# A change to a kernel

A Trainium2 kernel in raw Bass. Each change is traced through the code before it is run; then its result is given, and at the end why.

## The inputs

From the reference program:

~~~python
kernel_name = 'mk_conv_attn_hybrid_d2_conv_nchw128_r4_58730a'
~~~

The reference program's inputs, by name, type and shape:

~~~text
x: float32 [8, 32, 16, 16]
L0_conv_w_dw: float32 [16, 1, 5, 5]
L0_conv_ln_w: float32 [16]
L0_conv_w_off: float32 [3, 16]
L0_conv_wq: float32 [32, 32]
L0_conv_wk: float32 [32, 32]
L0_conv_wv: float32 [32, 32]
L0_conv_wo: float32 [32, 32]
L0_conv_rpe: float32 [4, 31, 31]
L1_ffn_gate_w: float32 [16, 32]
L1_ffn_gate_b: float32 [16]
L1_ffn_weight1: float32 [16, 33, 128]
L1_ffn_weight2: float32 [16, 129, 32]
~~~

## The kernel

This version passes the check below. Parts that the changes do not touch are left out, as marked.

~~~python
from contextlib import ExitStack
import numpy as np
import concourse.bass as bass
from concourse import mybir
F32 = mybir.dt.float32
BF16 = mybir.dt.bfloat16
U32 = mybir.dt.uint32
ALU = mybir.AluOpType
ACT = mybir.ActivationFunctionType
AX = mybir.AxisListType
P = 128
B, C = 8, 32
IMG = 16
M = IMG * IMG
NHALF = M // P
G = 2
GC = C // G
HG = 2
DH = C // (G * HG)
KS, STRIDE, PAD = 5, 4, 2
PADIMG = IMG + 2 * PAD
NK = IMG // STRIDE
N = NK * NK
RPE = 2 * IMG - 1
RPAD = RPE + 1
MAXSHIFT = 4
WIN = IMG + 1 + MAXSHIFT
NE, HID = 16, 128
E4 = P // C
EQ = NE // E4
TOPK = 8
NT = 2
B4 = B // NT
EPS = 1e-5
BUSY = {
# ... lines 36 to 39 left out
QK_SCALE = float(DH) ** -0.5
OFFSET = 1.0 / NK * 0.5 * (IMG - 1)
SCORE_BOUND = float(C)
TAKEN = -3e38
SQRT_SET, LN_EXP_SET, GELU_SET = 3, 6, 10
SHUT = 2.0 ** 40
def columns(*widths):
    places, at = {}, 0
    for name, width in widths:
        places[name] = (at, at + width)
        at += width
    return places, at
CONST_COLS, NCONST = columns(
# ... lines 53 to 57 left out
CONST_CUTS = (0, CONST_COLS["ident"][0], CONST_COLS["same_b4"][0], CONST_COLS["shut"][0], NCONST)
WEIGHT_COLS, NWEIGHT = columns(
    ("wq", G * C), ("dw", KS * KS), ("ln_w", 1), ("w_off", 3), ("wkvo", 3 * G * C), ("rpe", G * HG * RPAD),
    ("gate_w", NE), ("gate_b", 1), ("bias1", NE), ("bias2", C))
WEIGHT_CUT = WEIGHT_COLS["wkvo"][0]
def table_columns():
    half = 0.5 * (IMG - 1)
    at = half * ((0.5 / IMG * 2 - 1) - ((np.arange(NK) + 0.5) / NK * 2 - 1)) + IMG - 1
    least = np.floor(at - OFFSET).astype(int)
    assert (np.floor(at + OFFSET) - least).max() <= MAXSHIFT
    return least.tolist(), at - least
def shape_constants():
    c = np.zeros((P, NCONST), np.float32)
    def put(name, a):
        lo, hi = CONST_COLS[name]
        c[:, lo:hi] = np.broadcast_to(np.asarray(a, np.float64).reshape(len(a), -1), (P, hi - lo))
# ... lines 74 to 85 left out
    ref_y, ref_x = np.repeat(ref, NK), np.tile(ref, NK)
# ... lines 87 to 100 left out
def build(nc, x_in, consts_in, weights_in, w1_in, w2_in, out):
    with ExitStack() as ctx:
        def sb(name, shape, dt=F32):
            return ctx.enter_context(nc.sbuf_tensor(name, shape, dt))
        def sem(name):
            return ctx.enter_context(nc.semaphore(name))
        ps = ctx.enter_context(nc.psum_tensor("ps", [P, 8 * 512], F32))
        def bank(n, cols=512):
            return ps[:, 512 * n:512 * n + cols]
# ... lines 110 to 114 left out
        def const(name):
            lo, hi = CONST_COLS[name]
            return cst[:, lo:hi]
        def weight(name):
            lo, hi = WEIGHT_COLS[name]
            return wts[:, lo:hi]
        ident, same_b = const("ident"), const("same_b")
# ... lines 122 to 187 left out
        ln_c = sb("ln_c", [P, 2, NHALF, B, C])
        ln_sq = sb("ln_sq", [P, NHALF, B, C + 1])
        ln_ss = sb("ln_ss", [P, 2, NHALF, B])
        ln_log = sb("ln_log", [P, 2, NHALF, B])
        ln_rstd = sb("ln_rstd", [P, 2, NHALF, B])
        c_scaled = sb("c_scaled", [P, NHALF, B, C])
        u_sq = sb("u_sq", [P, NHALF, B, C + 1])
        t1 = sb("t1", [P, NHALF, B, C])
        t1_t = sb("t1_t", [P, NT, M])
        e_tok = sb("e_tok", [P, B, NHALF, M])
        e_sum = sb("e_sum", [P, B, NHALF])
        e_rec = sb("e_rec", [P, B, NHALF])
        ot = sb("ot", [P, NT, M])
        o_n = sb("o_n", [P, NHALF, B, C])
        t2 = sb("t2", [P, NHALF, B, C])
        t2_t = sb("t2_t", [P, NT, M])
        logits = sb("logits", [P, M])
        g_low = sb("g_low", [P, 1])
        g_exp = sb("g_exp", [P, M])
        g_sum = sb("g_sum", [P, 1])
        g_rec = sb("g_rec", [P, 1])
# ... lines 209 to 213 left out
        picked_t = sb("picked_t", [P, NHALF, P])
        pooled = sb("pooled", [P, EQ, E4, B])
        hidden_blk = sb("hidden_blk", [P, EQ, E4, E4, B])
        out2_blk = sb("out2_blk", [P, B, C])
        y_sb = sb("y_sb", [P, NT, M])
        xnt_ps = bank(0).rearrange("p (h g c) -> p h g c", h=NHALF, g=G)
        off_ps = [bank(n, G * B * N) for n in (0, 1, 4)]
        row_ps = [ps[:, 1024 * g:1024 * g + 1024].rearrange("p (r c) -> p r c", c=RPAD) for g in range(G)]
        pt_ps = ps[:, 0:1024].rearrange("p (h g t m) -> p h g t m", h=NHALF, g=G, t=NT)
        t1t_ps = [bank(t, M) for t in range(NT)]
        ot_ps = [bank(t, M) for t in range(NT)]
        y_ps = [bank(t, M) for t in range(NT)]
        qpad_ps = [bank(2 + g, PADIMG * PADIMG).rearrange("p (y x) -> p y x", y=PADIMG) for g in range(G)]
        q_ps = [qpad_ps[g][:, PAD:PAD + IMG, PAD:PAD + IMG] for g in range(G)]
        att_ps = [bank(2 + h, B * C) for h in range(NHALF)]
        t2t_ps = [bank(n, M) for n in (2, 7)]
        g_ps = bank(3, M)
        xs_ps = bank(4, G * P).rearrange("p (g n) -> p g n", g=G)
        kv_ps = [bank(n, G * P).rearrange("p (g n) -> p g n", g=G) for n in (5, 4)]
# ... lines 233 to 235 left out
        pickt_ps = [bank(n, P) for n in (4, 3)]
        recrow_ps = bank(2, P)[0:C]
        out2_ps = bank(7, C)
        pool_ps = bank(5, P)[0:C]
        cen_ps = bank(6, G * N)
        var_ps = bank(7, G * N)
        tx_ps = ps[:, 7 * 512 + 64:7 * 512 + 64 + G]
        lg_ps = ps[:, 3072:4096].rearrange("p (h g t k j) -> p h g t k j", h=NHALF, g=G, t=NT, k=HG)
        hid_ps = bank(6, P).rearrange("p (q e b) -> p q e b", q=EQ, e=E4)
        s_banks = [(2, 3), (6, 7), (2, 3), (4, 5)]
        first_banks = [(2, 3), (4, 5)]
        def banks(pair, cols):
            return ps[:, 512 * pair[0]:512 * pair[0] + 1024].rearrange("p (b q) -> p b q", b=2)[:, :, 0:cols]
        x_loaded = [sem(f"x_loaded{g}") for g in range(G)]
        const_loaded = [sem(f"const_loaded{n}") for n in range(4)]
        weights_loaded = [sem(f"weights_loaded{n}") for n in range(2)]
        w1_loaded, w2_loaded = sem("w1_loaded"), sem("w2_loaded")
        stored = sem("stored")
        dve_step, pool_step, act_step = sem("dve_step"), sem("pool_step"), sem("act_step")
        gn_var_ready, gn_std_ready, xn_ready = sem("gn_var_ready"), sem("gn_std_ready"), sem("xn_ready")
# ... lines 256 to 276 left out
        hat_smp_ready = sem("hat_smp_ready")
        part_ready = [sem(f"part_ready{g}") for g in range(G)]
        logits_done, d_sub_ready = sem("logits_done"), sem("d_sub_ready")
        d_exp_ready, d_rec_ready = sem("d_exp_ready"), sem("d_rec_ready")
        d_prob_ready = [sem(f"d_prob_ready{h}") for h in range(NHALF)]
        prob_turned, prob_copied, att_done = sem("prob_turned"), sem("prob_copied"), sem("att_done")
        ln_c_ready, ln_sq_ready, ln_ss_ready, ln_log_ready, ln_rstd_ready = (
            sem("ln_c_ready"), sem("ln_sq_ready"), sem("ln_ss_ready"), sem("ln_log_ready"), sem("ln_rstd_ready"))
        t1_ready, t1_turned = sem("t1_ready"), sem("t1_turned")
        t1_copied = [sem(f"t1_copied{t}") for t in range(NT)]
        scores_done, exp_ready, e_sum_ready = sem("scores_done"), sem("exp_ready"), sem("e_sum_ready")
        c_scaled_ready, e_rec_ready = sem("c_scaled_ready"), sem("e_rec_ready")
        ot_done, ot_copied, o_turned, x2_ready = sem("ot_done"), sem("ot_copied"), sem("o_turned"), sem("x2_ready")
        t2_ready, t2_turned, g_done = sem("t2_ready"), sem("t2_turned"), sem("g_done")
        t2_copied = [sem(f"t2_copied{t}") for t in range(NT)]
        logits_copied, g_low_ready, g_exp_ready = sem("logits_copied"), sem("g_low_ready"), sem("g_exp_ready")
        chosen_ready, picked_turned, picked_copied = sem("chosen_ready"), sem("picked_turned"), sem("picked_copied")
        g_rec_ready, rec_spread = sem("g_rec_ready"), sem("rec_spread")
        pooled_done, pooled_ready, hidden_done = sem("pooled_done"), sem("pooled_ready"), sem("hidden_done")
# ... lines 296 to 298 left out
        def conv_view(g, i):
            rows = qpad_ps[g][:, STRIDE * i:STRIDE * i + KS, :]
            return bass.AP(tensor=rows.tensor, offset=rows.offset,
                           ap=[list(rows.ap[0]), [STRIDE, NK], [PADIMG, KS], [1, KS]])
        def hidden_diagonal():
            first = hidden_blk[:, :, 0, 0, :]
            return bass.AP(tensor=first.tensor, offset=first.offset,
                           ap=[list(first.ap[0]), [E4 * E4 * B, EQ], [E4 * B + B, E4], [1, B]])
        block = ctx.enter_context(nc.Block())
        def tap(engine, product, g, window, shift, weights, x0=0):
            return engine.tensor_tensor(
                product[:, g, :, :, x0:], window[:, :, x0 + shift:IMG + shift].rearrange("p (y h) x -> p h y x", h=HG),
                weights[:, g, x0:].unsqueeze(1).unsqueeze(1).to_broadcast([P, HG, IMG, IMG - x0]), ALU.mult)
        def by_denominator(engine, h):
            return engine.tensor_tensor(d_prob[:, h], d_exp[:, h], d_rec[:, h].unsqueeze(2).to_broadcast([P, 32, N]),
                                        ALU.mult)
        def scale_by_sum(engine, t):
            batches = slice(B4 * t, B4 * t + B4)
            return engine.tensor_tensor(
                c_scaled[:, :, batches], ln_c[:, 0, :, batches],
                e_sum[:, batches].rearrange("p b h -> p h b").unsqueeze(3).to_broadcast([P, NHALF, B4, C]), ALU.mult)
        @block.sync
        def _(sp):
            def load_const(n):
                cols = slice(CONST_CUTS[n], CONST_CUTS[n + 1])
                sp.dma_start(cst[:, cols], consts_in[:, cols]).then_inc(const_loaded[n], 16)
# ... lines 325 to 331 left out
            for t in range(NT):
                for b in range(B4):
                    sp.dma_start(x_nat[C * b:C * b + C, t, :],
                                 x_in[:, GC * (B4 * t + b):GC * (B4 * t + b) + GC, :]).then_inc(x_nat_loaded, 16)
            sp.wait_ge(y_ready, 1)
            sp.dma_start(out[0], y_sb[:, 0, :]).then_inc(stored, 16)
            sp.wait_ge(stored, 32)
        @block.gpsimd
        def _(pool):
            steps = [0]
            def link(ins):
                steps[0] += 1
                ins.then_inc(pool_step, 1)
                pool.wait_ge(pool_step, steps[0])
            nc.gpsimd.memset(ln_sq[:, :, :, C:C + 1], EPS).then_inc(eps_set, 1)
            nc.gpsimd.memset(left[:, :, :, :, 0:1], 0.0).then_inc(left_edge_zeroed, 1)
            nc.gpsimd.memset(pooled[:, :, :, :], 0.0).then_inc(pooled_zeroed, 1)
            nc.gpsimd.memset(hidden_blk[:, :, :, :, :], 0.0).then_inc(hidden_zeroed, 1)
            def blocks(dst, src, n_groups, width):
                return nc.gpsimd.tensor_tensor(
                    dst, src.unsqueeze(2).to_broadcast([P, n_groups, B, width]),
                    same_b.unsqueeze(1).unsqueeze(3).to_broadcast([P, n_groups, B, width]), ALU.mult)
            pool.wait_ge(weights_loaded[0], 16)
            pool.wait_ge(const_loaded[0], 16)
            blocks(wblk[:, 0, 1], wq[:, 1].rearrange("p (g o) -> p g o", g=G), G, GC).then_inc(wq_ready, 1)
            pool.wait_ge(weights_loaded[1], 16)
            pool.wait_ge(const_loaded[2], 16)
            same_b4 = const("same_b4").rearrange("p (t b) -> p t b", t=NT)
            rpe = weight("rpe").rearrange("p (g k) -> p g k", g=G)
            nc.gpsimd.tensor_tensor(
                rpe_blk[:, :, :, :], rpe.unsqueeze(2).to_broadcast([P, G, 4, HG * RPAD]),
                const("minus_b4").unsqueeze(1).unsqueeze(3).to_broadcast([P, G, 4, HG * RPAD]),
                ALU.mult).then_inc(rpe_blk_ready, 1)
            link(nc.gpsimd.tensor_scalar(wk_s[:, :, :], wkvo[:, 0], QK_SCALE, None, ALU.mult))
            for g in range(G):
                blocks(wblk[:, 1, g], wk_s[:, g].rearrange("p (g o) -> p g o", g=G), G, GC).then_inc(wkvo_ready, 1)
                blocks(wblk[:, 2, g], wkvo[:, 1, g].rearrange("p (g o) -> p g o", g=G), G, GC).then_inc(wkvo_ready, 1)
            pool.wait_ge(const_loaded[1], 16)
            nc.gpsimd.tensor_copy(back_to_n[:, :].rearrange("p (r x) -> p x r", x=NK),
                                  ident.rearrange("p (x r) -> p x r", x=NK)).then_inc(back_to_n_ready, 1)
            pool.wait_ge(off_n_ready, 1)
            for g in range(G):
                blocks(woblk[:, g].unsqueeze(1), wkvo[:, 2, g].unsqueeze(1), 1, C).then_inc(wkvo_ready, 1)
            nc.gpsimd.tensor_tensor(
                gate_blk[:, :, :, :], weight("gate_w").unsqueeze(1).unsqueeze(3).to_broadcast([P, NT, NE, B]),
                same_b4.unsqueeze(2).to_broadcast([P, NT, NE, B]), ALU.mult).then_inc(gate_blk_ready, 1)
            pool.wait_ge(txh_ready, 1)
            link(nc.gpsimd.tensor_scalar(tx[:, :], txh[:, :], -OFFSET, const("ref_x"), ALU.mult, ALU.add))
            for g in range(G):
                last = nc.gpsimd.tensor_scalar(over[:, g, :], const("steps"), tx[:, g:g + 1], None, ALU.is_le)
            link(last)
            link(nc.gpsimd.tensor_tensor(odd_over[:, :], over[:, :, 0], over[:, :, 1], ALU.subtract))
            nc.gpsimd.tensor_tensor(odd[:, :], odd_over[:, :], over[:, :, 2], ALU.add).then_inc(masks_ready, 1)
            link(nc.gpsimd.tensor_tensor(pairs[:, :, :], over[:, :, 0::2], over[:, :, 1::2], ALU.add))
            link(nc.gpsimd.tensor_tensor(whole[:, :], pairs[:, :, 0], pairs[:, :, 1], ALU.add))
# ... lines 387 to 390 left out
            link(nc.gpsimd.tensor_scalar(tap_prev[:, :, :], dist[:, :, :], -1.0, 0.0, ALU.mult, ALU.max))
            pool.wait_ge(hat_smp_ready, 1)
            for h in range(NHALF):
                nc.gpsimd.tensor_tensor(w_smp[:, h], hat_smp[:, h], hat_smp[:, 2], ALU.mult).then_inc(w_smp_ready, 1)
            link(nc.gpsimd.tensor_tensor(tap_both[:, :, :], tap_next[:, :, :], tap_prev[:, :, :], ALU.add))
            nc.gpsimd.tensor_scalar(tap_here[:, :, :], tap_both[:, :, :], -1.0, 1.0, ALU.mult,
                                    ALU.add).then_inc(taps_ready, 1)
            pool.wait_ge(win_copied, 1)
            pool.wait_ge(taps_ready, 1)
            tap(nc.gpsimd, left, 0, win, -1, tap_prev, 1).then_inc(part_ready[0], 1)
            tap(nc.gpsimd, right, 0, win, 1, tap_next).then_inc(part_ready[0], 1)
            tap(nc.gpsimd, here, 0, win, 0, tap_here).then_inc(part_ready[0], 1)
            pool.wait_ge(wo_c_ready, 1)
            for g in range(G):
                blocks(woblk_c[:, g].unsqueeze(1), wo_c[:, g].unsqueeze(1), 1, C).then_inc(wkvo_ready, 1)
            pool.wait_ge(d_rec_ready, 1)
            by_denominator(nc.gpsimd, 0).then_inc(d_prob_ready[0], 1)
            pool.wait_ge(ln_c_ready, NHALF)
            pool.wait_ge(e_sum_ready, NHALF + 1)
            scale_by_sum(nc.gpsimd, 0).then_inc(c_scaled_ready, 1)
            pool.wait_ge(e_rec_ready, 1)
            for h in range(NHALF):
                last = nc.gpsimd.tensor_tensor(
                    o_n[:, h], ln_c[:, 1, h],
                    e_rec[:, :, h].unsqueeze(2).to_broadcast([P, B, C]), ALU.mult)
            link(last)
            for h in range(NHALF):
                nc.gpsimd.tensor_tensor(x2[:, h], o_n[:, h], ln_c[:, 0, h], ALU.subtract).then_inc(x2_ready, 1)
        @block.scalar
        def _(act):
            act.dma_start(x_sb[:, 1, :], x_in[1]).then_inc(x_loaded[1], 16)
            act.dma_start(wts[:, 0:WEIGHT_CUT], weights_in[:, 0:WEIGHT_CUT]).then_inc(weights_loaded[0], 16)
            def load_table(functions):
                nc.scalar.add_instruction(mybir.InstLoadActFuncSet(
                    name=nc.get_next_instruction_name(), act_func_set_id=functions, ins=[], outs=[]))
# ... lines 426 to 430 left out
            def copy_q(g):
                act.wait_ge(off_ready, g + 1)
                nc.scalar.activation(q_sb[:, g].rearrange("p (y x) -> p y x", y=IMG), q_ps[g],
                                     ACT.Copy).then_inc(q_copied, 1)
            act.wait_ge(xn_turned, 1)
            nc.scalar.activation(xn_tok[:, :, :, :], xnt_ps, ACT.Copy, scale=0.5).then_inc(xn_tok_copied, 1)
            copy_q(0)
            act.wait_ge(centered, 1)
            nc.scalar.activation(off_sq[:, :], cen_ps, ACT.Square).then_inc(squared, 1)
            act.wait_ge(var_done, 1)
            nc.scalar.activation(off_std[:, :], var_ps, ACT.Sqrt, bias=const("eps")).then_inc(off_std_ready, 1)
# ... lines 442 to 450 left out
            def distance(a, k, axis, place):
                act.wait_ge(points_ready, axis + 1)
                return nc.scalar.activation(a[:, k], points[:, axis], ACT.Abs, bias=const(place)[:, k:k + 1],
                                            scale=-1.0)
            for k in range(4):
                distance(a_rel, k, 0, "at_row").then_inc(a_rel_ready, 1)
            for k in range(3):
                distance(a_smp, k, 0 if k < NHALF else 1, "at_pixel").then_inc(a_smp_ready, 1)
            act.wait_ge(a_smp_ready, 3)
            nc.scalar.activation(hat_smp[:, :, :], a_smp[:, :, :], ACT.Relu, bias=1.0, scale=-1.0).then_inc(
                hat_smp_ready, 1)
            act.wait_ge(off_done, 4)
            nc.scalar.activation(half_tanh[:, :], off_ps[2], ACT.Tanh, scale=0.5).then_inc(half_tanh_ready, 1)
            load_table(LN_EXP_SET)
            act.wait_ge(shifts_done, 1)
            nc.scalar.activation(win[:, :, :], row_ps[0][:, :, 0:IMG + 1], ACT.Copy).then_inc(win_copied, 1)
            def copy_heads(w, ready):
                for hh in range(HG):
                    nc.scalar.activation(kv[:, w, :, :, hh], kv_ps[w].rearrange("p g (t j) -> p g t j", t=NT), ACT.Copy,
                                         scale=const("head")[:, hh:hh + 1]).then_inc(ready, 1)
            act.wait_ge(k_done, 1)
            copy_heads(0, k_ready)
# ... lines 473 to 476 left out
            act.wait_ge(d_sub_ready, 2)
            nc.scalar.activation(d_exp[:, 1], d_sub[:, 1], ACT.Exp).then_inc(d_exp_ready, 1)
            act.wait_ge(vo_done, 1)
            nc.scalar.activation(vo_c[:, :, :, :], voc_ps, ACT.Copy).then_inc(vo_copied, 1)
            for h in range(NHALF):
                act.wait_ge(prob_turned, h + 1)
                nc.scalar.activation(prob_t[:, h], pt_ps[:, h], ACT.Copy).then_inc(prob_copied, 1)
            act.wait_ge(vo_done, 2)
            nc.scalar.activation(vo[:, :, :, :], vo_ps, ACT.Copy).then_inc(vo_copied, 1)
            for h in range(NHALF):
                act.wait_ge(att_done, h + 1)
                centred = att_ps[h].rearrange("p (b c) -> p b c", b=B)
                nc.scalar.activation(ln_sq[:, h, :, 0:C], centred, ACT.Square,
                                     scale=float(C) ** -0.5).then_inc(ln_sq_ready, 1)
                nc.scalar.activation(ln_c[:, 0, h], centred, ACT.Copy).then_inc(ln_c_ready, 1)
            def inverse_root(k, h):
                act.wait_ge(ln_ss_ready, NHALF * k + h + 1)
                nc.scalar.activation(ln_log[:, k, h], ln_ss[:, k, h], ACT.Ln).then_inc(ln_log_ready, 1)
                act.wait_ge(ln_log_ready, NHALF * k + h + 1)
                nc.scalar.activation(ln_rstd[:, k, h], ln_log[:, k, h], ACT.Exp, scale=-0.5).then_inc(ln_rstd_ready, 1)
            for h in range(NHALF):
                inverse_root(0, h)
            act.wait_ge(t1_turned, 1)
            nc.scalar.activation(t1_t[:, 0], t1t_ps[0], ACT.Copy).then_inc(t1_copied[0], 1)
            def exponent(dst, scores):
                return nc.scalar.activation(dst, scores, ACT.Exp, bias=const("bound"))
            for h in range(NHALF):
                act.wait_ge(scores_done, h + 1)
                exponent(e_tok[:, 0:2, h], banks(first_banks[h], M)).then_inc(exp_ready, 1)
            for n in range(1, B // 2):
                act.wait_ge(scores_done, NHALF + n)
                exponent(e_tok[:, 2 * n:2 * n + 2].rearrange("p b h q -> p b (h q)"),
                         banks(s_banks[n], 512)).then_inc(exp_ready, 1)
            for t in range(NT):
                act.wait_ge(ot_done, t + 1)
                nc.scalar.activation(ot[:, t], ot_ps[t], ACT.Copy).then_inc(ot_copied, 1)
            for h in range(NHALF):
                act.wait_ge(ln_c_ready, NHALF + h + 1)
                nc.scalar.activation(u_sq[:, h, :, 0:C], ln_c[:, 1, h], ACT.Square,
                                     scale=float(C) ** -0.5).then_inc(ln_sq_ready, 1)
            for h in range(NHALF):
                inverse_root(1, h)
            act.wait_ge(t2_turned, 1)
            nc.scalar.activation(t2_t[:, 0], t2t_ps[0], ACT.Copy).then_inc(t2_copied[0], 1)
            act.wait_ge(g_done, 1)
            nc.scalar.activation(logits[:, :], g_ps, ACT.Copy).then_inc(logits_copied, 1)
            act.wait_ge(g_low_ready, 1)
            nc.scalar.activation(g_exp[:, :], logits[:, :], ACT.Exp, bias=g_low[:, 0:1],
# ... lines 525 to 529 left out
            act.wait_ge(y_done, 2)
            nc.scalar.activation(y_sb[:, 1, :], y_ps[1], ACT.Copy).then_inc(act_step, 1)
            act.wait_ge(act_step, 1)
            act.dma_start(out[1], y_sb[:, 1, :]).then_inc(stored, 16)
        @block.tensor
        def _(pe):
            mm = nc.tensor.matmul
            def nx_rows(nx):
                return slice(nx * P // NK, (nx + 1) * P // NK)
            def keep_busy(wait, n_bank):
                for _ in range(BUSY[wait]):
                    mm(bank(n_bank, P), zeros[:, :], zeros[:, :], start=True, stop=True)
# ... lines 542 to 557 left out
            pe.wait_ge(off_ready, G)
            mm(cen_ps, const("center"), off[:, :], start=True, stop=True).then_inc(centered, 1)
            pe.wait_ge(squared, 1)
            mm(var_ps, const("avg"), off_sq[:, :], start=True, stop=True).then_inc(var_done, 1)
            pe.wait_ge(const_loaded[3], 16)
            mm(off_ps[2].rearrange("p (g b n) -> p g b n", g=G, b=B), const("shut"),
# ... lines 564 to 568 left out
            def offset(j, start=True):
                return mm(off_ps[j], weight("w_off")[:, j:j + 1].to_broadcast([P, P]), cols, start=start, stop=True)
# ... lines 571 to 600 left out
            def project(w):
                for g in range(G):
                    for gi in range(G):
                        last = mm(kv_ps[w][:, g], wblk[:, 1 + w, gi, g].rearrange("p b o -> p (b o)"), xs[:, gi],
                                  start=(gi == 0), stop=(gi == G - 1))
                return last
            def turn_on(part, g, h, start=False):
                for hh in range(HG):
                    last = mm(lg_ps[:, h, g, :, hh], part[:, g, hh, 8 * h:8 * h + 8].rearrange("p y x -> p (y x)"),
                              back_to_n[:, :].rearrange("p (t j) -> p t j", t=NT), start=(start and hh == 0),
                              stop=True, is_transpose=True, skip_group_check=True)
                return last
# ... lines 613 to 662 left out
            for h in range(NHALF):
                pe.wait_ge(prob_copied, h + 1)
                for t in range(NT):
                    for g in range(G):
                        last = mm(att_ps[h][:, P * t:P * t + P], prob_t[:, h, g, t], vo_c[:, g, t],
                                  start=False, stop=(g == G - 1), skip_group_check=True)
                last.then_inc(att_done, 1)
            t1_rows = t1[:, :, :, :].rearrange("p h b c -> p h (b c)")
            keep_busy("t1_ready", 6)
            pe.wait_ge(t1_ready, NHALF)
            for t in range(NT):
                for h in range(NHALF):
                    last = nc.tensor.transpose(t1t_ps[t][:, h * P:(h + 1) * P], t1_rows[:, h, P * t:P * t + P], ident)
                last.then_inc(t1_turned, 1)
            def score_pair(n, h):
                for k in range(2):
                    last = mm(bank(s_banks[n][k])[:, M * h:M * h + M],
                              t1_t[C * ((2 * n + k) % B4):C * ((2 * n + k) % B4) + C, n // 2, h * P:(h + 1) * P],
                              t1_t[C * ((2 * n + k) % B4):C * ((2 * n + k) % B4) + C, n // 2, :],
                              start=(h == 0), stop=True, skip_group_check=True)
                return last
            def score_first(h):
                for k in range(2):
                    last = mm(bank(first_banks[h][k], M), t1_t[C * k:C * k + C, 0, h * P:(h + 1) * P],
                              t1_t[C * k:C * k + C, 0, :], start=True, stop=True, skip_group_check=True)
                return last
            def attend(b, h):
                rows = slice(C * (b % B4), C * (b % B4) + C)
                return mm(ot_ps[b // B4][rows], t1[:, h, b], e_tok[:, b, h], start=(h == 0), stop=(h == NHALF - 1))
            def turn_back(t):
                pe.wait_ge(ot_copied, t + 1)
                for h in range(NHALF):
                    last = nc.tensor.transpose(bank(4 + h)[:, t * P:(t + 1) * P], ot[:, t, h * P:(h + 1) * P], ident)
                last.then_inc(o_turned, 1)
            keep_busy("t1_copied", 6)
            pe.wait_ge(ln_c_ready, NHALF)
            pe.wait_ge(vo_copied, 2)
            pe.wait_ge(t1_copied[0], 1)
            score_first(0).then_inc(scores_done, 1)
            pe.wait_ge(t1_copied[1], 1)
            score_pair(1, 0)
            score_first(1).then_inc(scores_done, 1)
            score_pair(1, 1).then_inc(scores_done, 1)
            pe.wait_ge(exp_ready, NHALF)
            score_pair(2, 0)
            score_pair(3, 0)
            score_pair(2, 1).then_inc(scores_done, 1)
            score_pair(3, 1).then_inc(scores_done, 1)
            pe.wait_ge(exp_ready, NHALF + 1)
            for h in range(NHALF):
                for b in range(B4):
                    last = attend(b, h)
            last.then_inc(ot_done, 1)
            for n in (2, 3):
                pe.wait_ge(exp_ready, NHALF + n)
                for h in range(NHALF):
                    for b in (2 * n, 2 * n + 1):
                        last = attend(b, h)
            last.then_inc(ot_done, 1)
            turn_back(0)
            turn_back(1)
            for t in range(NT):
                for g in range(G):
                    mm(y_ps[t].rearrange("p (h m) -> p h m", h=NHALF), vo[:, g, t], prob_t[:, :, g, t],
                       start=(g == 0), stop=False, skip_group_check=True)
            keep_busy("t2_ready", 6)
            t2_rows = t2[:, :, :, :].rearrange("p h b c -> p h (b c)")
# ... lines 730 to 747 left out
            for h in range(NHALF):
                pe.wait_ge(chosen_ready, h + 1)
                nc.tensor.transpose(pickt_ps[h], chosen[:, h * P:(h + 1) * P], ident).then_inc(picked_turned, 1)
            pe.wait_ge(g_rec_ready, 1)
            mm(recrow_ps, g_rec[:, 0:1].to_broadcast([P, C]), ident, start=True, stop=True).then_inc(rec_spread, 1)
            for h in range(NHALF):
                pe.wait_ge(picked_copied, h + 1)
# ... lines 755 to 788 left out
        def _(dve):
            steps = [0]
            def link(ins):
                steps[0] += 1
                ins.then_inc(dve_step, 1)
                dve.wait_ge(dve_step, steps[0])
# ... lines 795 to 833 left out
            stt(out=wo_c[:, :, :], in0=wo_sum[:, :].unsqueeze(2).to_broadcast([P, G, C]), scalar=-1.0 / C,
                in1=wkvo[:, 2], op0=ALU.mult, op1=ALU.add).then_inc(wo_c_ready, 1)
            for axis in range(2):
                dve.wait_ge(tanh_ready, axis + 1)
                stt(out=points[:, axis].rearrange("p (q n) -> p q n", n=N),
                    in0=th[:, axis].rearrange("p (q n) -> p q n", n=N), scalar=OFFSET,
                    in1=const("points")[:, axis * N:(axis + 1) * N].unsqueeze(1).to_broadcast([P, G * B, N]),
                    op0=ALU.mult, op1=ALU.add).then_inc(points_ready, 1)
            for k in range(4):
                dve.wait_ge(a_rel_ready, k + 1)
                ts(minus_hat_rel[:, k], a_rel[:, k], -1.0, 0.0, ALU.add, ALU.min).then_inc(hat_rel_ready, 1)
            def shifted(g, width, mask, by):
                return nc.vector.copy_predicated(
                    row_ps[g][:, :, 0:width], mask.bitcast(U32).unsqueeze(2).to_broadcast([P, IMG * HG, width]),
                    row_ps[g][:, :, by:by + width])
# ... lines 849 to 858 left out
            stt(out=xs[:, :, :].rearrange("p g n -> p (g n)"), in0=half_tanh[:, :], scalar=1.0,
                in1=xs_ps.rearrange("p g n -> p (g n)"), op0=ALU.add, op1=ALU.mult).then_inc(xs_ready, 1)
            shifted(1, IMG + 1, odd[:, 1:2], 1).then_inc(shifts_done, 1)
            dve.wait_ge(shifts_done, 2)
            dve.wait_ge(taps_ready, 1)
            dve.wait_ge(left_edge_zeroed, 1)
            tap(nc.vector, left, 1, row_ps[1], -1, tap_prev, 1).then_inc(part_ready[1], 1)
            tap(nc.vector, right, 1, row_ps[1], 1, tap_next).then_inc(part_ready[1], 1)
            tap(nc.vector, here, 1, row_ps[1], 0, tap_here).then_inc(part_ready[1], 1)
            lg_rows = [lg_ps[:, h].rearrange("p g t k (b n) -> p (g t k b) n", n=N) for h in range(NHALF)]
            for h in range(NHALF):
# ... lines 870 to 873 left out
            for h in range(NHALF):
                dve.wait_ge(d_exp_ready, h + 1)
                link(reduce(d_sum[:, h], d_exp[:, h], AX.X, ALU.add))
                if h == 0:
                    nc.vector.reciprocal(d_rec[:, h], d_sum[:, h]).then_inc(d_rec_ready, 1)
                else:
                    link(nc.vector.reciprocal(d_rec[:, h], d_sum[:, h]))
                    by_denominator(nc.vector, h).then_inc(d_prob_ready[h], 1)
            def by_token(a):
                return a.unsqueeze(2).to_broadcast([P, B, C])
            dve.wait_ge(eps_set, 1)
            for h in range(NHALF):
                dve.wait_ge(ln_sq_ready, h + 1)
                reduce(ln_ss[:, 0, h], ln_sq[:, h], AX.X, ALU.add).then_inc(ln_ss_ready, 1)
            for h in range(NHALF):
                dve.wait_ge(ln_rstd_ready, h + 1)
                dve.wait_ge(ln_c_ready, h + 1)
                tt(t1[:, h], ln_c[:, 0, h], by_token(ln_rstd[:, 0, h]), ALU.mult).then_inc(t1_ready, 1)
            dve.wait_ge(t1_turned, 2)
            nc.vector.tensor_copy(t1_t[:, 1], t1t_ps[1]).then_inc(t1_copied[1], 1)
            for h in range(NHALF):
                dve.wait_ge(exp_ready, h + 1)
                reduce(e_sum[:, 0:2, h], e_tok[:, 0:2, h], AX.X, ALU.add).then_inc(e_sum_ready, 1)
            for n in range(1, B // 2):
                dve.wait_ge(exp_ready, NHALF + n)
                reduce(e_sum[:, 2 * n:2 * n + 2], e_tok[:, 2 * n:2 * n + 2], AX.X, ALU.add).then_inc(e_sum_ready, 1)
            dve.wait_ge(e_sum_ready, NHALF + 3)
            sums = e_sum[:, :, :].rearrange("p b h -> p h b")
            scale_by_sum(nc.vector, 1).then_inc(c_scaled_ready, 1)
            for h in range(NHALF):
                stt(out=u_sq[:, h, :, C], in0=sums[:, h], scalar=EPS, in1=sums[:, h], op0=ALU.mult, op1=ALU.mult)
            dve.wait_ge(o_turned, NT)
            dve.wait_ge(c_scaled_ready, NT)
            for h in range(NHALF):
                tt(ln_c[:, 1, h], o_ps[h], c_scaled[:, h], ALU.add).then_inc(ln_c_ready, 1)
            for h in range(NHALF):
                dve.wait_ge(ln_sq_ready, NHALF + h + 1)
                reduce(ln_ss[:, 1, h], u_sq[:, h], AX.X, ALU.add).then_inc(ln_ss_ready, 1)
            for h in range(NHALF):
                dve.wait_ge(ln_rstd_ready, NHALF + h + 1)
                tt(t2[:, h], ln_c[:, 1, h], by_token(ln_rstd[:, 1, h]), ALU.mult).then_inc(t2_ready, 1)
            nc.vector.reciprocal(e_rec[:, :, :], e_sum[:, :, :]).then_inc(e_rec_ready, 1)
            dve.wait_ge(t2_turned, NT)
            nc.vector.tensor_copy(t2_t[:, 1], t2t_ps[1]).then_inc(t2_copied[1], 1)
            dve.wait_ge(logits_copied, 1)
            link(nc.vector.max(top[:, :], logits[:, :]))
            ts(g_low[:, :], top[:, 0:1], -1.0, None, ALU.mult).then_inc(g_low_ready, 1)
            link(nc.vector.match_replace(rest[:, :], top[:, :], logits[:, :], TAKEN))
            dve.wait_ge(g_exp_ready, 1)
            for h in range(NHALF):
                tokens = slice(P * h, P * h + P)
                stt(out=chosen[:, tokens], in0=rest[:, tokens], scalar=0.5 * TAKEN, in1=g_exp[:, tokens],
                    op0=ALU.is_le, op1=ALU.mult).then_inc(chosen_ready, 1)
                if h == 0:
                    nc.vector.reciprocal(g_rec[:, :], g_sum[:, :]).then_inc(g_rec_ready, 1)
            for h in range(NHALF):
                dve.wait_ge(picked_turned, h + 1)
                nc.vector.tensor_copy(picked_t[:, h], pickt_ps[h]).then_inc(picked_copied, 1)
            dve.wait_ge(g_rec_ready, 1)
            dve.wait_ge(const_loaded[2], 16)
# ... lines 934 to 938 left out
            for e in range(E4):
                tt(pooled[C * e:C * e + C, :, e, :],
                   pool_ps.rearrange("p (b q e) -> p e q b", q=EQ, e=E4)[:, e],
                   rec_row[:, :].rearrange("p (q e b) -> p e q b", q=EQ, e=E4)[:, e],
                   ALU.mult).then_inc(pooled_ready, 1)
            dve.wait_ge(out2_done, 1)
            for t in range(NT):
                batches = slice(B4 * t, B4 * t + B4)
                tt(out2_blk[:, batches], out2_ps.unsqueeze(1).to_broadcast([P, B4, C]),
                   row_rec[:, batches].unsqueeze(2).to_broadcast([P, B4, C]), ALU.mult).then_inc(out2_ready, 1)
            dve.wait_ge(y_done, 1)
            nc.vector.tensor_copy(y_sb[:, 0, :], y_ps[0]).then_inc(y_ready, 1)
def kernel(x, L0_conv_w_dw, L0_conv_ln_w, L0_conv_w_off, L0_conv_wq, L0_conv_wk, L0_conv_wv, L0_conv_wo, L0_conv_rpe,
           L1_ffn_gate_w, L1_ffn_gate_b, L1_ffn_weight1, L1_ffn_weight2):
# ... lines 953 to 956 left out
    def put(name, a):
        lo, hi = WEIGHT_COLS[name]
        a = np.asarray(a).reshape(len(a), -1)
        w[:, lo:hi] = np.tile(a, (P // len(a), 1))
# ... lines 961 to 982 left out
    args = [nc.dram_tensor(name, a.shape, mybir.dt.from_np(a.dtype), kind="ExternalInput").ap()
            for name, a in arrays.items()]
    y = nc.dram_tensor("y", (NT, P, M), F32, kind="ExternalOutput").ap()
# ... lines 986 to 989 left out
~~~

## The check

Each version is built for the chip and then run in the instruction-level simulator with its race detector on. The run must end, and the outputs must be finite and agree with the reference within bounds. A version can fail by a data race, a semaphore race, a deadlock, NaN or inf, wrong values, a read of memory that it has not written, or a refusal by the build. The simulator fills memory that was never written with NaN and refuses most reads of bytes that still belong to an earlier tile.

## Change 1, to the kernel above

~~~diff
--- before.py
+++ after.py
@@ -196,6 +196,7 @@
         t1_t = sb("t1_t", [P, NT, M])
         e_tok = sb("e_tok", [P, B, NHALF, M])
         e_sum = sb("e_sum", [P, B, NHALF])
+        e_fold = sb("e_fold", [P, 2, 2, M // 2])
         e_rec = sb("e_rec", [P, B, NHALF])
         ot = sb("ot", [P, NT, M])
         o_n = sb("o_n", [P, NHALF, B, C])
@@ -220,7 +221,7 @@
         off_ps = [bank(n, G * B * N) for n in (0, 1, 4)]
         row_ps = [ps[:, 1024 * g:1024 * g + 1024].rearrange("p (r c) -> p r c", c=RPAD) for g in range(G)]
         pt_ps = ps[:, 0:1024].rearrange("p (h g t m) -> p h g t m", h=NHALF, g=G, t=NT)
-        t1t_ps = [bank(t, M) for t in range(NT)]
+        t1t_ps = [bank(h, NT * P).rearrange("p (t m) -> p t m", t=NT) for h in range(NHALF)]
         ot_ps = [bank(t, M) for t in range(NT)]
         y_ps = [bank(t, M) for t in range(NT)]
         qpad_ps = [bank(2 + g, PADIMG * PADIMG).rearrange("p (y x) -> p y x", y=PADIMG) for g in range(G)]
@@ -242,8 +243,7 @@
         tx_ps = ps[:, 7 * 512 + 64:7 * 512 + 64 + G]
         lg_ps = ps[:, 3072:4096].rearrange("p (h g t k j) -> p h g t k j", h=NHALF, g=G, t=NT, k=HG)
         hid_ps = bank(6, P).rearrange("p (q e b) -> p q e b", q=EQ, e=E4)
-        s_banks = [(2, 3), (6, 7), (2, 3), (4, 5)]
-        first_banks = [(2, 3), (4, 5)]
+        first_banks, second_banks, late_banks = [(2, 3), (4, 5)], (6, 7), [(2, 3), (4, 5)]
         def banks(pair, cols):
             return ps[:, 512 * pair[0]:512 * pair[0] + 1024].rearrange("p (b q) -> p b q", b=2)[:, :, 0:cols]
         x_loaded = [sem(f"x_loaded{g}") for g in range(G)]
@@ -283,7 +283,8 @@
         ln_c_ready, ln_sq_ready, ln_ss_ready, ln_log_ready, ln_rstd_ready = (
             sem("ln_c_ready"), sem("ln_sq_ready"), sem("ln_ss_ready"), sem("ln_log_ready"), sem("ln_rstd_ready"))
         t1_ready, t1_turned = sem("t1_ready"), sem("t1_turned")
-        t1_copied = [sem(f"t1_copied{t}") for t in range(NT)]
+        t1_copied = [sem(f"t1_copied{h}") for h in range(NHALF)]
+        folded_ready = sem("folded_ready")
         scores_done, exp_ready, e_sum_ready = sem("scores_done"), sem("exp_ready"), sem("e_sum_ready")
         c_scaled_ready, e_rec_ready = sem("c_scaled_ready"), sem("e_rec_ready")
         ot_done, ot_copied, o_turned, x2_ready = sem("ot_done"), sem("ot_copied"), sem("o_turned"), sem("x2_ready")
@@ -309,6 +310,8 @@
             return engine.tensor_tensor(
                 product[:, g, :, :, x0:], window[:, :, x0 + shift:IMG + shift].rearrange("p (y h) x -> p h y x", h=HG),
                 weights[:, g, x0:].unsqueeze(1).unsqueeze(1).to_broadcast([P, HG, IMG, IMG - x0]), ALU.mult)
+        def centred_ps(h):
+            return att_ps[h].rearrange("p (b c) -> p b c", b=B)
         def by_denominator(engine, h):
             return engine.tensor_tensor(d_prob[:, h], d_exp[:, h], d_rec[:, h].unsqueeze(2).to_broadcast([P, 32, N]),
                                         ALU.mult)
@@ -405,8 +408,14 @@
                 blocks(woblk_c[:, g].unsqueeze(1), wo_c[:, g].unsqueeze(1), 1, C).then_inc(wkvo_ready, 1)
             pool.wait_ge(d_rec_ready, 1)
             by_denominator(nc.gpsimd, 0).then_inc(d_prob_ready[0], 1)
+            def fold(n, e):
+                return nc.gpsimd.tensor_tensor(e_fold[:, n], e[:, :, 0:M // 2], e[:, :, M // 2:], ALU.add)
+            pool.wait_ge(exp_ready, 3)
+            fold(0, e_tok[:, 3]).then_inc(folded_ready, 1)
+            pool.wait_ge(exp_ready, 4)
+            fold(1, e_tok[:, 6:8, 0]).then_inc(folded_ready, 1)
             pool.wait_ge(ln_c_ready, NHALF)
-            pool.wait_ge(e_sum_ready, NHALF + 1)
+            pool.wait_ge(e_sum_ready, NHALF + 2)
             scale_by_sum(nc.gpsimd, 0).then_inc(c_scaled_ready, 1)
             pool.wait_ge(e_rec_ready, 1)
             for h in range(NHALF):
@@ -483,30 +492,37 @@
                 nc.scalar.activation(prob_t[:, h], pt_ps[:, h], ACT.Copy).then_inc(prob_copied, 1)
             act.wait_ge(vo_done, 2)
             nc.scalar.activation(vo[:, :, :, :], vo_ps, ACT.Copy).then_inc(vo_copied, 1)
-            for h in range(NHALF):
-                act.wait_ge(att_done, h + 1)
-                centred = att_ps[h].rearrange("p (b c) -> p b c", b=B)
-                nc.scalar.activation(ln_sq[:, h, :, 0:C], centred, ACT.Square,
-                                     scale=float(C) ** -0.5).then_inc(ln_sq_ready, 1)
-                nc.scalar.activation(ln_c[:, 0, h], centred, ACT.Copy).then_inc(ln_c_ready, 1)
             def inverse_root(k, h):
                 act.wait_ge(ln_ss_ready, NHALF * k + h + 1)
                 nc.scalar.activation(ln_log[:, k, h], ln_ss[:, k, h], ACT.Ln).then_inc(ln_log_ready, 1)
                 act.wait_ge(ln_log_ready, NHALF * k + h + 1)
                 nc.scalar.activation(ln_rstd[:, k, h], ln_log[:, k, h], ACT.Exp, scale=-0.5).then_inc(ln_rstd_ready, 1)
+            def square_centred(h):
+                act.wait_ge(att_done, h + 1)
+                nc.scalar.activation(ln_sq[:, h, :, 0:C], centred_ps(h), ACT.Square,
+                                     scale=float(C) ** -0.5).then_inc(ln_sq_ready, 1)
+            def keep_centred(h):
+                nc.scalar.activation(ln_c[:, 0, h], centred_ps(h), ACT.Copy).then_inc(ln_c_ready, 1)
+            square_centred(0)
+            keep_centred(0)
+            square_centred(1)
             for h in range(NHALF):
                 inverse_root(0, h)
             act.wait_ge(t1_turned, 1)
-            nc.scalar.activation(t1_t[:, 0], t1t_ps[0], ACT.Copy).then_inc(t1_copied[0], 1)
+            nc.scalar.activation(t1_t[:, :, 0:P], t1t_ps[0], ACT.Copy).then_inc(t1_copied[0], 1)
+            act.wait_ge(t1_ready, NHALF)
+            keep_centred(1)
             def exponent(dst, scores):
                 return nc.scalar.activation(dst, scores, ACT.Exp, bias=const("bound"))
             for h in range(NHALF):
                 act.wait_ge(scores_done, h + 1)
                 exponent(e_tok[:, 0:2, h], banks(first_banks[h], M)).then_inc(exp_ready, 1)
-            for n in range(1, B // 2):
-                act.wait_ge(scores_done, NHALF + n)
-                exponent(e_tok[:, 2 * n:2 * n + 2].rearrange("p b h q -> p b (h q)"),
-                         banks(s_banks[n], 512)).then_inc(exp_ready, 1)
+            act.wait_ge(scores_done, 3)
+            exponent(e_tok[:, 2:4].rearrange("p b h q -> p b (h q)"), banks(second_banks, 512)).then_inc(exp_ready, 1)
+            for h in range(NHALF):
+                act.wait_ge(scores_done, 3 + h + 1)
+                exponent(e_tok[:, B4:, h], banks(late_banks[h], 512).rearrange("p k (j q) -> p (k j) q", j=2)).then_inc(
+                    exp_ready, 1)
             for t in range(NT):
                 act.wait_ge(ot_done, t + 1)
                 nc.scalar.activation(ot[:, t], ot_ps[t], ACT.Copy).then_inc(ot_copied, 1)
@@ -669,22 +685,27 @@
                 last.then_inc(att_done, 1)
             t1_rows = t1[:, :, :, :].rearrange("p h b c -> p h (b c)")
             keep_busy("t1_ready", 6)
-            pe.wait_ge(t1_ready, NHALF)
-            for t in range(NT):
-                for h in range(NHALF):
-                    last = nc.tensor.transpose(t1t_ps[t][:, h * P:(h + 1) * P], t1_rows[:, h, P * t:P * t + P], ident)
+            for h in range(NHALF):
+                pe.wait_ge(t1_ready, h + 1)
+                for t in range(NT):
+                    last = nc.tensor.transpose(t1t_ps[h][:, t], t1_rows[:, h, P * t:P * t + P], ident)
                 last.then_inc(t1_turned, 1)
-            def score_pair(n, h):
-                for k in range(2):
-                    last = mm(bank(s_banks[n][k])[:, M * h:M * h + M],
-                              t1_t[C * ((2 * n + k) % B4):C * ((2 * n + k) % B4) + C, n // 2, h * P:(h + 1) * P],
-                              t1_t[C * ((2 * n + k) % B4):C * ((2 * n + k) % B4) + C, n // 2, :],
-                              start=(h == 0), stop=True, skip_group_check=True)
+            def score(scores, b, h, start=True):
+                rows = slice(C * (b % B4), C * (b % B4) + C)
+                return mm(scores, t1_t[rows, b // B4, h * P:(h + 1) * P], t1_t[rows, b // B4, :], start=start,
+                          stop=True, skip_group_check=True)
+            def score_first(h):
+                for b in range(2):
+                    last = score(bank(first_banks[h][b], M), b, h)
                 return last
-            def score_first(h):
-                for k in range(2):
-                    last = mm(bank(first_banks[h][k], M), t1_t[C * k:C * k + C, 0, h * P:(h + 1) * P],
-                              t1_t[C * k:C * k + C, 0, :], start=True, stop=True, skip_group_check=True)
+            def score_second(h):
+                for b in range(2, 4):
+                    last = score(bank(second_banks[b - 2])[:, M * h:M * h + M], b, h, start=(h == 0))
+                return last
+            def score_late(h):
+                for j in range(2):
+                    for k in range(2):
+                        last = score(bank(late_banks[h][k])[:, M * j:M * j + M], B4 + 2 * k + j, h, start=(j == 0))
                 return last
             def attend(b, h):
                 rows = slice(C * (b % B4), C * (b % B4) + C)
@@ -697,27 +718,24 @@
             keep_busy("t1_copied", 6)
             pe.wait_ge(ln_c_ready, NHALF)
             pe.wait_ge(vo_copied, 2)
-            pe.wait_ge(t1_copied[0], 1)
+            for h in range(NHALF):
+                pe.wait_ge(t1_copied[h], 1)
             score_first(0).then_inc(scores_done, 1)
-            pe.wait_ge(t1_copied[1], 1)
-            score_pair(1, 0)
+            score_second(0)
             score_first(1).then_inc(scores_done, 1)
-            score_pair(1, 1).then_inc(scores_done, 1)
-            pe.wait_ge(exp_ready, NHALF)
-            score_pair(2, 0)
-            score_pair(3, 0)
-            score_pair(2, 1).then_inc(scores_done, 1)
-            score_pair(3, 1).then_inc(scores_done, 1)
+            score_second(1).then_inc(scores_done, 1)
+            for h in range(NHALF):
+                pe.wait_ge(exp_ready, h + 1)
+                score_late(h).then_inc(scores_done, 1)
             pe.wait_ge(exp_ready, NHALF + 1)
             for h in range(NHALF):
                 for b in range(B4):
                     last = attend(b, h)
             last.then_inc(ot_done, 1)
-            for n in (2, 3):
-                pe.wait_ge(exp_ready, NHALF + n)
-                for h in range(NHALF):
-                    for b in (2 * n, 2 * n + 1):
-                        last = attend(b, h)
+            for h in range(NHALF):
+                pe.wait_ge(exp_ready, NHALF + 1 + h + 1)
+                for b in range(B4, B):
+                    last = attend(b, h)
             last.then_inc(ot_done, 1)
             turn_back(0)
             turn_back(1)
@@ -885,23 +903,32 @@
             for h in range(NHALF):
                 dve.wait_ge(ln_sq_ready, h + 1)
                 reduce(ln_ss[:, 0, h], ln_sq[:, h], AX.X, ALU.add).then_inc(ln_ss_ready, 1)
+            dve.wait_ge(ln_c_ready, 1)
             for h in range(NHALF):
                 dve.wait_ge(ln_rstd_ready, h + 1)
-                dve.wait_ge(ln_c_ready, h + 1)
-                tt(t1[:, h], ln_c[:, 0, h], by_token(ln_rstd[:, 0, h]), ALU.mult).then_inc(t1_ready, 1)
+                tt(t1[:, h], centred_ps(h) if h else ln_c[:, 0, h], by_token(ln_rstd[:, 0, h]),
+                   ALU.mult).then_inc(t1_ready, 1)
             dve.wait_ge(t1_turned, 2)
-            nc.vector.tensor_copy(t1_t[:, 1], t1t_ps[1]).then_inc(t1_copied[1], 1)
+            nc.vector.tensor_copy(t1_t[:, :, P:], t1t_ps[1]).then_inc(t1_copied[1], 1)
             for h in range(NHALF):
                 dve.wait_ge(exp_ready, h + 1)
                 reduce(e_sum[:, 0:2, h], e_tok[:, 0:2, h], AX.X, ALU.add).then_inc(e_sum_ready, 1)
-            for n in range(1, B // 2):
-                dve.wait_ge(exp_ready, NHALF + n)
-                reduce(e_sum[:, 2 * n:2 * n + 2], e_tok[:, 2 * n:2 * n + 2], AX.X, ALU.add).then_inc(e_sum_ready, 1)
-            dve.wait_ge(e_sum_ready, NHALF + 3)
+            def add_up(sums, e):
+                return reduce(sums, e, AX.X, ALU.add)
+            dve.wait_ge(exp_ready, 3)
+            add_up(e_sum[:, 2], e_tok[:, 2])
+            dve.wait_ge(folded_ready, 1)
+            add_up(e_sum[:, 3], e_fold[:, 0]).then_inc(e_sum_ready, 2)
+            dve.wait_ge(exp_ready, 4)
+            add_up(e_sum[:, 4:6, 0], e_tok[:, 4:6, 0])
+            dve.wait_ge(folded_ready, 2)
+            add_up(e_sum[:, 6:8, 0], e_fold[:, 1]).then_inc(e_sum_ready, 1)
+            dve.wait_ge(exp_ready, 5)
+            add_up(e_sum[:, B4:, 1], e_tok[:, B4:, 1]).then_inc(e_sum_ready, 1)
+            dve.wait_ge(e_sum_ready, NHALF + 4)
             sums = e_sum[:, :, :].rearrange("p b h -> p h b")
             scale_by_sum(nc.vector, 1).then_inc(c_scaled_ready, 1)
-            for h in range(NHALF):
-                stt(out=u_sq[:, h, :, C], in0=sums[:, h], scalar=EPS, in1=sums[:, h], op0=ALU.mult, op1=ALU.mult)
+            stt(out=u_sq[:, :, :, C], in0=sums, scalar=EPS, in1=sums, op0=ALU.mult, op1=ALU.mult)
             dve.wait_ge(o_turned, NT)
             dve.wait_ge(c_scaled_ready, NT)
             for h in range(NHALF):
~~~

### Trace

1. The hunks in order:
 - `e_fold` [P,2,2,128] F32 is added, 2 KiB per partition.
 - `t1t_ps` goes from per `t` to per `h`, still banks 0 and 1.
 - `s_banks` becomes `second_banks` (6,7) and `late_banks` [(2,3),(4,5)].
 - `t1_copied` is renamed per `h`; `folded_ready` is new.
 - `centred_ps(h)` is a view of bank 2+h.
 - Pool: two folds before the scaling; its `e_sum_ready` wait goes from 3 to 4.
 - ACT: `keep_centred(1)` moves after `t1_ready` 2; `t1_t` is copied by token half; the late exponents go per `h`.
 - PE: turning of `t1`, scores and late attention are reordered.
 - DVE: `t1[:, 1]` reads PSUM, `ln_c_ready` wait 2 becomes 1, the sums are split, one increment is 2, and one `stt` replaces two.

2. `e_fold` writes and shapes. `fold(0, e_tok[:, 3])`: the input is [P,2,256], the halves [P,2,128], the output `e_fold[:, 0]` [P,2,128]. `fold(1, e_tok[:, 6:8, 0])` has the same shapes over batches 6 and 7 at h=0. All operands are SBUF, so Pool may touch them. DVE reads slot 0 after `folded_ready` 1 and slot 1 after 2. Each slot is written once, so no reuse hazard exists. The growth is small.

3. Turning of `t1`. PE waits `t1_ready` 1, writes `t1t_ps[0][:, 0]` and `[:, 1]` (bank 0), and increments `t1_turned`; then it waits 2 and writes bank 1. ACT reads bank 0 after 1; DVE reads bank 1 after 2. While ACT reads bank 0, the turning on PE can write only bank 1, so no bank is shared. Banks 0 and 1 earlier held `pt_ps`; PE waited `prob_copied` 1 and 2 before `att_ps`, so those reads are over. `t1_t[:, :, 0:P]` [P,2,128] receives token half 0 of both groups, matching the old layout `t1_t[:, t, h*P:]`.

4. Does DVE read bank 3 beside another engine? `centred_ps(1)` is read after `ln_rstd_ready` 2, which follows `square_centred(1)` through `ln_sq_ready` 2, the reduce and `inverse_root(0, 1)`. That ACT square itself followed `att_done` 2, so the PE writes are finished. ACT reads bank 3 again only after `act.wait_ge(t1_ready, NHALF)`. PE overwrites bank 3 in `score_first(0)` only after `ln_c_ready` 2. The order is square, DVE, copy, PE. One PSUM input and one SBUF input on a `tensor_tensor` is legal, and the value is the one formerly copied.

5. Removed wait: DVE no longer waits `ln_c_ready` 2, yet `scale_by_sum(nc.vector, 1)` reads `ln_c[:, 0, :, 4:8]` for both h. Before it, DVE waits `exp_ready` 1. That exponent needs `scores_done` 1, which PE gives after `ln_c_ready` 2. `keep_centred(1)` therefore completes first. DVE's own increments to 3 and 4 come after `c_scaled_ready` 2, including Pool's, which waited `ln_c_ready` 2. No early wait can be met by the wrong increment.

6. Is there a cycle round the moved copy? ACT waits `t1_turned` 1 (needs `t1[0]`), copies, then waits `t1_ready` 2 (needs `ln_rstd_ready` 2, already given by ACT). PE reaches `t1_turned` 2 without `ln_c_ready` 2; DVE then gives `t1_copied[1]`. PE's wait on `vo_copied` 2 was served by ACT earlier. The chain moves forward.

7. Score counts. `score_first(0)` gives 1, `score_first(1)` 2, `score_second(1)` 3, `score_late(0)` 4, `score_late(1)` 5. ACT waits 1, 2, 3, 4, 5 in that order, and `exp_ready` ends at 5. Late 0 reuses banks 2,3 after `exp_ready` 1; late 1 reuses 4,5 after 2. Attention for batches 0-3 waits 3; for 4-7 it waits 4 (h=0) and 5 (h=1). `turn_back` writes banks 4,5 after `ot_copied`, which is behind the late exponents on ACT.

8. Layout of the late scores. `score_late` puts batch 4+2k+j in bank `late_banks[h][k]`, columns 256j. The view `p (k j) q` has step 256, count 4, so index 2k+j lands in `e_tok[:, 4+2k+j, h]`. j=0 carries `start`, clearing the bank's bits; j=1 without start overwrites columns 256-511, whose bits are clear. The values are right.

9. Do different row tiles write one bank? For k=0, b=4 uses `t1_t` rows 0-31 and b=5 rows 32-63, both into bank 2; one matmul into bank 3 lies between them. The old `score_pair` kept one row tile per bank between waits. The Trainium skill's PSUM page says that two TensorE writes from different row tiles into one bank × quadrant collide when simultaneous, and that software must separate them. Its TensorE page also says matmuls start and end in program order, though tiles may overlap. Nothing but queue order separates these two. This is a real hazard on the chip; whether the simulator flags writes of one in-order queue is not settled by the printed lines.

10. Late attention. `attend(b, h)` for b=4..7 writes quadrant b%4 of bank 1. At h=0 each starts its own quadrant; at h=1 each accumulates. Interleaving over b leaves other quadrants' bits alone. It contracts 128 rows, so no row tiling arises.

11. Coverage of `e_sum`. Batches 0:2 by h; batch 2 directly; batch 3 from fold 0; (4:6, h0) directly; (6:8, h0) from fold 1; (4:8, h1) directly. All 16 columns are written once. The increments are 1+1+2+1+1 = 6, matching `NHALF + 4`. Pool's wait at 4 is met by the increment of 2 on batch 3; batch 2, without an increment, is the preceding instruction on DVE's strict FIFO. Does that cover completion? The printed Pool loop over `over[:, g, :]` likewise signals only its last write, but that is Pool. For DVE, the Trainium skill calls the queue strict FIFO and says the next operation does not start until the pipeline empties, so the later completion signal stands behind the earlier write.

12. An increment of 2 on a compute instruction: the Trainium skill's quick reference says compute semaphores step by 1. No printed compute line uses 2. `then_inc` takes the count as an argument, and DMA lines pass 16; a refusal of 2 is possible but not shown. If accepted, the counts agree as in step 11.

13. Pool against DVE. Pool's folds need only `exp_ready` 3 and 4, which depend on ACT and PE, and on DVE only for work ahead of its waits for the folds. DVE waits for the folds; Pool then waits `e_sum_ready` 4, which needs only fold 0, already issued. No cycle forms. `scale_by_sum(…, 0)` reads `e_sum` columns 0:4 while DVE writes 4:8, disjoint bytes.

14. The merged `stt`: `u_sq[:, :, :, C]` [P,2,8] with `sums` [P,2,8] permuted. It follows the wait at 6 on DVE, and its reader comes after `ln_sq_ready`, given after the later `ln_c` adds. The same 16 values are written.

15. Weighing: orders, counts and layouts close. The riskiest new access is the DVE read of `centred_ps(1)`, closed by `act.wait_ge(t1_ready, NHALF)` and PE's `ln_c_ready` wait. What remains is the row-tile sharing of step 9, which would show as a bank conflict, and the step of 2. Neither is a certain failure in the check. The forecast is a pass.

Verdict before the run: it passes the check (chance of passing: 81 in 100).

### Result

The version failed with a data race.

~~~text
PsumBankConflict: PSUM bank conflict (core 0): PE WRITE(ps) and the earlier PE WRITE(ps) both use PSUM bank 2, partitions 0-31, and nothing orders them: the earlier instruction is PE instruction #288 and engine PE is only synchronized with PE instructions through #281. PSUM collision: two Tensor Engine matmuls from different row tiles (stationary operands at SBUF partitions 0 and 32, tiling mode 32x128) write the same PSUM bank quadrant (partitions 0-127 and 0-127) without ordering. The PE array runs different row tiles of one tiling mode concurrently; on trn2 this is NRT error 1004 (PSUM_COLLISION) at 4 or more fp32 columns per matmul and silently wrong sums at 1-2 columns.
Prior Instruction I-611 :  PE Matmult wait:S[exp_ready]>=1 out=[dt.float32@ps_set+1024:[[4096, 128], [1, 256]]] in=[dt.float32@t1_t_set+256:[[512, 32], [1, 256]], dt.float32@t1_t_set+256:[[512, 32], [1, 128]]] start_tensor_calc=True stop_tensor_calc=True tile_size=(32, 128) tile_position=(0, 0) 
Current Instruction I-613 :  PE Matmult out=[dt.float32@ps_set+1280:[[4096, 128], [1, 256]]] in=[dt.float32@t1_t_set+16640:[[512, 32], [1, 256]], dt.float32@t1_t_set+16640:[[512, 32], [1, 128]]] start_tensor_calc=False stop_tensor_calc=True tile_size=(32, 128) tile_position=(32, 0) 
~~~

## Trying a fix

Step 9 found this: I-611 is b=4 of `score_late(0)`, SBUF partition 0, and I-613 is b=5, partition 32, both in bank 2. The pairs 6/7 in bank 3 and all of `score_late(1)` repeat it. A completion wait between j=0 and j=1 supplies the order.

~~~diff
--- before.py
+++ after.py
@@ -285,5 +285,5 @@
         t1_ready, t1_turned = sem("t1_ready"), sem("t1_turned")
         t1_copied = [sem(f"t1_copied{h}") for h in range(NHALF)]
-        folded_ready = sem("folded_ready")
+        folded_ready, late_begun = sem("folded_ready"), sem("late_begun")
         scores_done, exp_ready, e_sum_ready = sem("scores_done"), sem("exp_ready"), sem("e_sum_ready")
         c_scaled_ready, e_rec_ready = sem("c_scaled_ready"), sem("e_rec_ready")
@@ -707,4 +707,8 @@
                     for k in range(2):
                         last = score(bank(late_banks[h][k])[:, M * j:M * j + M], B4 + 2 * k + j, h, start=(j == 0))
+                        if j == 0:
+                            last.then_inc(late_begun, 1)
+                    if j == 0:
+                        pe.wait_ge(late_begun, 2 * h + 2)
                 return last
             def attend(b, h):
~~~

Both j=0 matmuls raise `late_begun`, and PE waits for 2 at h=0 and 4 at h=1 before writing j=1, so each bank's two row tiles are ordered. The increments precede their wait and need nothing after it, so no cycle forms. The semaphore total is the small new risk. A hidden fault in the split sums or the increment of 2 weighs more, though their counts close. Chance of passing: 88 in 100.

The patched version passed the check.

The run confirms that the wait on `late_begun` closes the reported conflict and that no other fault stops the check; the patched version was not run on a chip. The patch cures the fault and keeps the change whole. It gives up the overlap of j=0 with j=1, and the first j=1 matmul waits also for the j=0 matmul of the other bank, slightly more than its own bank needs. The row-tile rule asks for no further wait in the printed code.

## Why change 1 failed

The PSUM page's rule decides the case: different row tiles may not access one PSUM bank at the same time, and software must order them. Queue order on TensorE is not that order.

Before the change, `score_pair` gave each late batch its own bank, so both token halves written there came from one row tile.

The hazard is one of the chip too, though neither version was run there: the PSUM page gives error 1004 at 4 or more fp32 columns per matmul.

The trace in hindsight. Step 9 found the exact pair and quoted the right rule, then left it open: "whether the simulator flags writes of one in-order queue is not settled by the printed lines." Step 15 turned that into "Neither is a certain failure in the check." Yet the check lists a race detector, and step 15 itself named a bank conflict as what remained. With no wait between batches 4 and 5, the hazard stood on every schedule and should have ranked first.

Step 8's "The values are right" holds only if no collision occurs.

Step 11 rests completion on the pipeline emptying. The Vector page says this is not a data-visibility fence, so that ground is too strong. The patched version keeps those unsignalled sums and passed.

The increment that step 12 doubted also remains there: `then_inc(e_sum_ready, 2)` was accepted by build and simulator. Behaviour on a chip: not run.

To carry over. When a change packs matmuls with fewer than 128 contraction rows into shared PSUM banks, list for each bank × quadrant the start partition of every stationary operand between two waits that show the earlier matmuls complete. Different row tiles of one tiling mode there need ordering beyond the TensorE queue, as the PSUM page states.
